# A change to a kernel

A Trainium2 kernel in raw Bass. Each change is traced through the code before it is run; then its result is given, and at the end why.

## The inputs

From the reference program:

~~~python
kernel_name = 'mk_flamingo_gated_d1_seqx_r4_4e4fe0'
~~~

The reference program's inputs, by name, type and shape:

~~~text
x: float32 [2, 1024, 256]
ctx_768: float32 [2, 64, 192]
g_xattn: float32 [1]
g_ffn: float32 [1]
L0_xattn_g_x: float32 [256]
L0_xattn_b_x: float32 [256]
L0_xattn_g_c: float32 [192]
L0_xattn_b_c: float32 [192]
L0_xattn_Wq: float32 [256, 1024]
L0_xattn_Wk: float32 [192, 1024]
L0_xattn_Wv: float32 [192, 1024]
L0_xattn_Wo: float32 [1024, 256]
L0_ffn_router_w: float32 [256, 8]
L0_ffn_router_b: float32 [8]
L0_ffn_w1: float32 [8, 256, 512]
L0_ffn_b1: float32 [8, 512]
L0_ffn_w2: float32 [8, 512, 256]
L0_ffn_b2: float32 [8, 256]
L0_ffn_sw1: float32 [2, 256, 512]
L0_ffn_sb1: float32 [2, 512]
L0_ffn_sw2: float32 [2, 512, 256]
L0_ffn_sb2: float32 [2, 256]
~~~

## The kernel

This version passes the check below. Parts that the changes do not touch are left out, as marked.

~~~python
import numpy as np
import concourse.bass as bass
from concourse import mybir
from contextlib import ExitStack
F32 = mybir.dt.float32
F32R = mybir.dt.float32r
I32 = mybir.dt.int32
U32 = mybir.dt.uint32
ALU = mybir.AluOpType
ACT = mybir.ActivationFunctionType
AX = mybir.AxisListType
P = 128
BATCH, SEQ, D = 2, 1024, 256
TOK = BATCH * SEQ
NT = TOK // P
TPB = SEQ // P
KD = D // P
# ... lines 18 to 21 left out
E, S, HID = 8, 2, 512
HC = HID // P
SHC = S * HC
TOPK = 2
SLOT_TILES = TOK * TOPK // P + E - 1
SLOTS = SLOT_TILES * P
SUB = 256
TPS = SUB // P
NSUB = TOK // SUB
EARLY = 6
PAIRS = SHC // 2
# ... lines 33 to 37 left out
GROUPS = ((0, 4), (4, 8), (8, NT))
LEAD = 4
ROW = D + 1
# ... lines 41 to 43 left out
def build(nc, x, ctx, g_xattn, g_ffn, g_x, b_x, g_c, b_c, Wq, Wk, Wv, Wo,
          router_w, router_b, w1, b1, w2, b2, sw1, sb1, sw2, sb2, out):
    st = ExitStack()
    with st:
# ... lines 48 to 54 left out
        y_tok = nc.dram_tensor("y_tok", [TOPK * TOK + SLOTS, D], F32, kind="Internal").ap()
        HT_WORDS, W_WORDS, SW_WORDS = SHC * SUB, E * HC * D, S * KD * HID
        AT_X = 0
        AT_COLS = AT_X + NT * D
        AT_Y = AT_COLS + 2 * KD * SUB
        AT_YT = AT_Y + NT * ROW
        AT_W = AT_YT + KD * TOK
        AT_SW = AT_W + 2 * W_WORDS
        AT_STEP = AT_SW + 4 * SW_WORDS
        AT_W2 = AT_STEP + 2 * SUB * 2 + 2 * HT_WORDS
        END = AT_W2 + W_WORDS
        assert AT_COLS + W_WORDS <= AT_YT + EARLY * KD * SUB
        ALIGN = 32
        origin = -(-nc.sbuf_base // ALIGN) * ALIGN
        sb("mapped", [P, END])
        def at_words(name, shape, word, dt=F32):
            return nc.alloc_sbuf_tensor_at(name, shape, dt, offset=origin + 4 * word)
        def split(name, shape, hi_word, lo_word):
            return (at_words(name + "_hi", shape, hi_word, F32R), at_words(name + "_lo", shape, lo_word, F32R))
        xs_all = at_words("xs_all", [P, NT, D], AT_X)
        y_all = at_words("y_all", [P, NT, ROW], AT_Y)
        yT = at_words("yT", [P, NT, KD, P], AT_YT)
        A_WORDS = BATCH * KD * HJ
        A = split("A", [P, BATCH, KD, HJ], AT_W, AT_W + A_WORDS)
        VW = split("VW", [P, BATCH, NPAIR, D], AT_W + 2 * A_WORDS, AT_W + 3 * A_WORDS)
        w1_raw = at_words("w1_raw", [P, E, KD, HID], AT_W)
        w1_s = split("w1", [P, E, KD, HID], AT_W + W_WORDS, AT_W)
        w2_raw = at_words("w2_raw", [P, E, HC, D], AT_W2)
        w2_s = split("w2", [P, E, HC, D], AT_COLS, AT_W2)
        sw_raw = at_words("sw_raw", [P, 2 * SW_WORDS], AT_SW + 2 * SW_WORDS)
        sw_s = split("sw", [P, 2 * SW_WORDS], AT_SW, AT_SW + 2 * SW_WORDS)
        sw1_s = [v[:, 0:SW_WORDS].rearrange("p (s k n) -> p s k n", s=S, k=KD) for v in sw_s]
        sw2_s = [v[:, SW_WORDS:].rearrange("p (m n) -> p m n", m=SHC) for v in sw_s]
        wk_sb = at_words("wk_sb", [P, KC, INNER], AT_Y)
        wv_sb = at_words("wv_sb", [P, KC, INNER], AT_Y + KC * INNER)
        wq_sb = at_words("wq_sb", [P, KD, INNER], AT_YT)
        wo_sb = at_words("wo_sb", [P, NPAIR, D], AT_YT + KD * INNER)
# ... lines 92 to 101 left out
        assert end <= AT_W + 4 * A_WORDS
        (Eb0, Eb1, half_sum, zbuf, xn_raw, xn_hi, xn_lo, pt_hi, pt_lo, ybuf, yTb, vbd), scratch = row_of(AT_STEP, [
            ("Eb0", [P, H, CTX], F32), ("Eb1", [P, H, CTX], F32), ("half_sum", [P, H, CTX // 2], F32),
            ("zbuf", [P, 2, D], F32), ("xn_raw", [P, 2, KD, P], F32), ("xn_hi", [P, 2, KD, P], F32R),
            ("xn_lo", [P, 2, KD, P], F32R), ("pt_hi", [P, NPAIR, P], F32R), ("pt_lo", [P, NPAIR, P], F32R),
            ("ybuf", [P, 2, D], F32), ("yTb", [P, 2, KD, P], F32), ("vbd", [P, NPAIR, BATCH, P], F32)])
        Eb = (Eb0, Eb1)
        NVEC, NCVEC = SHC + 2 * KD + E * HC, 2 * KC
        PADT, PADE = NT // 2, E // 2
        (zero_row, vec_rows, cvec_rows, b2_rows, st1, ones, before, iota_e_i, iota_tile_i, iota_slot_i, iota_e, iota_tile, iota_slot,
         oh, chosen, run_t0, run_t1, run_e0, run_e1, full_tile, tiles_e, start_e, tot, place, picked, pos_f, passed,
         emap_f, dif, ex, den), end = row_of(scratch, [
             ("zero_row", [P, ROW], F32), ("vec_rows", [NVEC, P], F32), ("cvec_rows", [NCVEC, CK], F32), ("b2_rows", [COPIES * GAP, D], F32),
             ("st1", [P, NT, 6], F32), ("ones", [P, P], F32),
             ("before", [P, P], F32),
             ("iota_e_i", [P, E], I32), ("iota_tile_i", [P, NT], I32), ("iota_slot_i", [P, SLOT_TILES], I32),
             ("iota_e", [P, E], F32), ("iota_tile", [P, NT], F32), ("iota_slot", [P, SLOT_TILES], F32),
             ("oh", [P, TOPK, NT, E], F32), ("chosen", [P, NT, E], F32),
# ... lines 120 to 132 left out
        early = shared_buffers("early", AT_COLS, AT_STEP)
        late = shared_buffers("late", AT_W + W_WORDS, AT_W + W_WORDS + 2 * KD * SUB)
# ... lines 135 to 167 left out
        emap = sb("emap", [P, SLOT_TILES], I32)
# ... lines 169 to 179 left out
        ld_sw, ld_w1, ld_w2 = (sem(n) for n in ("ld_sw", "ld_w1", "ld_w2"))
# ... lines 181 to 201 left out
        sw_hi_ready, sw_ready, w1_hi_ready, w1_ready, w2_hi_ready, w2_dve, w2_pool = (
            sem(n) for n in ("sw_hi_ready", "sw_ready", "w1_hi_ready", "w1_ready", "w2_hi_ready", "w2_dve", "w2_pool"))
        route, chosen_ready, count_psum, dif_ready, ex_ready, pos_ready, routed_all = (
            sem(n) for n in ("route", "chosen_ready", "count_psum", "dif_ready", "ex_ready", "pos_ready", "routed_all"))
        cols_hi, cols_ready, comb_ready, ct_psum, bias_hi, cur_ready, sh_psum, sh_raw, sh_hi, sh_lo, acc_psum, acc_free = (
            sem(n) for n in ("cols_hi", "cols_ready", "comb_ready", "ct_psum", "bias_hi", "cur_ready", "sh_psum", "sh_raw",
                             "sh_hi", "sh_lo", "acc_psum", "acc_free"))
        second_choice, scattered = sem("second_choice"), sem("scattered")
# ... lines 210 to 215 left out
        bias_psum, bias_added = sem("bias_psum"), sem("bias_added")
# ... lines 217 to 221 left out
        y_tok_tiles = y_tok[0:TOPK * TOK, :].rearrange("(k t p) d -> p k t d", k=TOPK, p=P)
        block = st.enter_context(nc.Block())
        def at(t):
            return bass.ds(t, 1)
        def peeled(t):
            return isinstance(t, int)
        STEPS = range(-LEAD, NT + 3)
        LOOP0, LOOP1 = LEAD, NT - LEAD
# ... lines 230 to 232 left out
        def attention(eng, step, before={}):
            for i in range(STEPS.start, LOOP0):
                if i in before:
                    before[i]()
                step(i, i % 2, lambda t: 0 <= t < NT, i)
            with eng.Fori(0, (LOOP1 - LOOP0) // 2) as j:
                for par in range(2):
                    step(LOOP0 + par + j * 2, par, lambda t: True, None)
            for i in range(LOOP1, STEPS.stop):
                if i in before:
# ... lines 243 to 273 stand in the diff
        def _(sp):
            sp.dma_start(ctx_sb[:, :], ctx.rearrange("b j c -> (b j) c")).then_inc(ld_ctx, 16)
            sp.dma_start(wk_sb[0:CK], Wk.rearrange("(k p) n -> p k n", p=CK)).then_inc(ld_k, 16)
# ... lines 277 to 296 left out
            sp.dma_start(x_slot_tiles.rearrange("s p d -> p s d"),
                         zero_row[:, :].unsqueeze(1).broadcast_to([P, SLOT_TILES, ROW])).then_inc(zero_filled, 16)
            sp.wait_ge(o_psum, NT)
            sp.dma_start(w1_raw[:, :, :, :], w1.rearrange("e (k p) n -> p e k n", p=P)).then_inc(ld_w1, 16)
# ... lines 301 to 303 left out
            sp.dma_start(w2_raw[:, :, :, :], w2.rearrange("e (m p) n -> p e m n", p=P)).then_inc(ld_w2, 16)
            sp.wait_ge(scattered, 16 * TOPK * NT)
            sp.wait_ge(sh_lo, EARLY * PAIRS)
# ... lines 307 to 316 left out
            sp.wait_ge(ye_psum, SLOT_TILES)
            sp.wait_ge(y_stored[0], 16 * ((SLOT_TILES + 1) // 2))
            sp.wait_ge(y_stored[1], 16 * (SLOT_TILES // 2))
# ... lines 320 to 323 left out
            with sp.Fori(0, NT // TPS) as t:
                sp.wait_ge(out_ready, t * TPS + TPS)
                tiles = bass.ds(t * TPS, TPS)
                sp.dma_start(out_rows[:, tiles, :], xs_all[:, tiles, :]).then_inc(out_stored, 16)
            sp.wait_ge(out_stored, 16 * NT // TPS)
        @block.gpsimd
        def _(pool):
# ... lines 331 to 346 left out
            nc.gpsimd.iota(iota_slot_i[:, :], [[1, SLOT_TILES]], base=0, channel_multiplier=0).then_inc(counters, 1)
            nc.gpsimd.iota(spare[:, :], [[P, SLOT_TILES]], base=TOPK * TOK, channel_multiplier=1).then_inc(counters, 1)
            nc.gpsimd.memset(comb_cur[:, :, :], 0.0).then_inc(counters, 1)
            nc.gpsimd.memset(zero_row[:, 0:D], 0.0).then_inc(zeros_ready, 1)
            nc.gpsimd.iota(zero_row[:, D:].bitcast(I32), [[1, 1]], base=TOPK * TOK + SLOTS, channel_multiplier=0
                           ).then_inc(zeros_ready, 1)
            def twice(group):
                first, end = GROUPS[group]
# ... lines 355 to 379 left out
            def step(i, par, has, fixed):
                q = 1 - par
                if has(i + 1):
                    pool.wait_ge(exp_ready, i + 2)
                    if fixed is None or i >= 0:
                        pool.wait_ge(sum_ready, i + 1)
                    nc.gpsimd.tensor_tensor(half_sum[:, :, :], Eb[q][:, :, 0:CTX // 2], Eb[q][:, :, CTX // 2:], ALU.add
                                            ).then_inc(half_ready, 1)
                if has(i - 1):
                    pool.wait_ge(mv2_ready, i)
                    nc.gpsimd.tensor_tensor(ve2[:, q:q + 1], mv2[:, q, 1:2], eps_col[:, :], ALU.add).then_inc(ve2_ready, 1)
                    pool.wait_ge(ve2_ready, i)
                    nc.gpsimd.tensor_tensor(r2[:, q:q + 1], ve2[:, q:q + 1], minus_half[:, 0:1], ALU.pow
                                            ).then_inc(r2_ready, 1)
                if has(i + 1):
                    pool.wait_ge(rcp_ready, i + 2)
                    for g in range(2):
                        heads = slice(g * H // 2, (g + 1) * H // 2)
                        nc.gpsimd.tensor_tensor(Eb[q][:, heads, :], Eb[q][:, heads, :],
                                                rinv[:, q, heads].unsqueeze(2).broadcast_to([P, H // 2, CTX]), ALU.mult
                                                ).then_inc(p_ready, 1)
                if has(i + 3):
                    pool.wait_ge(xn_hi_ready, i + 4)
                    nc.gpsimd.tensor_tensor(xn_lo[:, q, :, :], xn_raw[:, q, :, :], xn_hi[:, q, :, :].bitcast(F32),
                                            ALU.subtract).then_inc(xn_ready, 1)
                if fixed in SW_STEPS:
                    for n in SW_STEPS[fixed]:
                        piece = slice(n * SW_PIECE, (n + 1) * SW_PIECE)
                        pool.wait_ge(sw_hi_ready, n + 1)
                        nc.gpsimd.tensor_tensor(sw_s[1][:, piece], sw_raw[:, piece], sw_s[0][:, piece].bitcast(F32),
                                                ALU.subtract).then_inc(sw_ready, 1)
            (cols_h, cols_l), stage, (hT_h, hT_l) = early
            def columns_rest(c):
                pool.wait_ge(cols_hi, c + 1)
                nc.gpsimd.tensor_tensor(cols_l[:, :, :, :], yT[:, c * TPS:(c + 1) * TPS, :, :],
                                        cols_h[:, :, :, :].bitcast(F32), ALU.subtract).then_inc(cols_ready, 1)
            attention(pool, step, {-1: others, NT - 2: first_names, NT - 1: lambda: columns_rest(0)})
            for c in LATER:
                for j in range(PAIRS):
                    pool.wait_ge(sh_hi, c * PAIRS + j + 1)
                    pair = slice(2 * j, 2 * j + 2)
                    nc.gpsimd.tensor_tensor(hT_l[:, pair, :], stage[:, j % 2, :, :], hT_h[:, pair, :].bitcast(F32),
                                            ALU.subtract).then_inc(sh_lo, 1)
                columns_rest(c + 1)
# ... lines 424 to 426 left out
            for k in range(TOPK):
                if k:
                    pool.wait_ge(scattered, 16 * NT)
                    name_rows(k)
                pool.wait_ge(second_choice, k + 1)
# ... lines 432 to 439 stand in the diff
                pool.wait_ge(ye_ready, s + 1)
                nc.gpsimd.indirect_dma_start(y_tok, bass.IndirectOffsetOnAxis(ap=dest[:, s:s + 1], axis=0),
                                             ysl[:, s % 2, :], None).then_inc(y_stored[s % 2], 16)
        @block.scalar
        def _(act):
# ... lines 445 to 449 left out
            for v, n in ((sb1.rearrange("s (m p) -> (s m) p", p=P), SHC), (g_x.rearrange("(k p) -> k p", p=P), KD),
                         (b_x.rearrange("(k p) -> k p", p=P), KD), (b1.rearrange("e (m p) -> (e m) p", p=P), E * HC)):
# ... lines 452 to 455 left out
            nc.scalar.activation(cvec_col[:, :], bank[0][0:CK, 2 * P:2 * P + NCVEC], ACT.Copy).then_inc(cvec_ready, 1)
# ... lines 457 to 460 left out
            def blocks(dst, n, src, scale):
# ... lines 462 to 464 left out
                for a in range(2):
                    rows = slice(a * DH, (a + 1) * DH)
                    nc.scalar.activation(dst[rows, g * 4:(g + 1) * 4, :, a * CTX:(a + 1) * CTX], src[rows],
                                         ACT.Copy, scale=float(scale)).then_inc(kv_ready, 1)
# ... lines 469 to 472 left out
            nc.scalar.activation(vec_col[:, :], bank[7][:, 0:NVEC], ACT.Copy).then_inc(vec_ready, 1)
# ... lines 474 to 481 left out
            def values_out():
                for n in range(2):
                    blocks(vbd, 2 + n, bank[V_BANKS[n]], 1.0)
                for n, (b, c) in enumerate(VW_ORDER):
                    act.wait_ge(vw_psum, n + 1)
                    nc.scalar.activation(VW[0][:, b, c:c + 2, :],
                                         bank[VW_BANKS[n % len(VW_BANKS)]].rearrange("p (c n) -> p c n", c=2),
                                         ACT.Copy).then_inc(vw_hi, 1)
                act.wait_ge(ld_gate, 32)
                nc.scalar.activation(tg[:, :], gate[:, :], ACT.Tanh).then_inc(tg_ready, 1)
            def step(i, par, has, fixed):
# ... lines 493 to 504 left out
                if has(i + 3):
# ... lines 506 to 513 left out
                    nc.scalar.activation(xn_hi[:, q, :, :], xn_raw[:, q, :, :], ACT.Copy).then_inc(xn_hi_ready, 1)
# ... lines 515 to 520 left out
                if has(i - 1):
# ... lines 522 to 525 left out
                    nc.scalar.activation(yTb[:, q, :, :], src, ACT.Copy)
                    nc.scalar.activation(yT[:, at(i - 1), :, :].rearrange("p a k n -> p (a k) n"), src, ACT.Copy
                                         ).then_inc(yt_ready, 1)
                    nc.scalar.activation(y_all[:, at(i - 1), 0:D].rearrange("p a d -> p (a d)"), ybuf[:, q, :], ACT.Copy
                                         ).then_inc(y_kept, 1)
                if fixed in SW_STEPS:
                    act.wait_ge(ld_sw, 32)
                    for n in SW_STEPS[fixed]:
                        piece = slice(n * SW_PIECE, (n + 1) * SW_PIECE)
                        nc.scalar.activation(sw_s[0][:, piece], sw_raw[:, piece], ACT.Copy).then_inc(sw_hi_ready, 1)
            def columns(c, buffers):
                nc.scalar.activation(buffers[0][0][:, :, :, :], yT[:, bass.ds(c * TPS, TPS), :, :], ACT.Copy
                                     ).then_inc(cols_hi, 1)
            def shared(c, buffers, pairs=range(PAIRS)):
                _, stage, (hT_h, _) = buffers
                for j in pairs:
                    act.wait_ge(sh_psum, c * PAIRS + (j + 1))
                    if not (peeled(c) and c * PAIRS + j < 2):
                        act.wait_ge(sh_lo, c * PAIRS + (j - 1))
                    for u in range(2):
                        last = nc.scalar.activation(stage[:, j % 2, u, :], bank[2 + j][:, u * SUB:(u + 1) * SUB], ACT.Gelu,
                                                    bias=sb1_col[:, 2 * j + u:2 * j + u + 1])
                    last.then_inc(sh_raw, 1)
                    act.wait_ge(sh_raw, c * PAIRS + (j + 1))
                    nc.scalar.activation(hT_h[:, 2 * j:2 * j + 2, :], stage[:, j % 2, :, :], ACT.Copy).then_inc(sh_hi, 1)
            def first_columns():
                act.wait_ge(yt_ready, TPS)
                columns(0, early)
            attention(act, step, {-2: fold_out, -1: values_out, NT - 2: first_columns,
                                  NT: lambda: shared(0, early, HALVES[0]), NT + 1: lambda: shared(0, early, HALVES[1])})
            act.wait_ge(yt_ready, NT)
            columns(1, early)
            act.wait_ge(dif_ready, 1)
# ... lines 559 to 574 stand in the diff
                                     ).then_inc(xt_hi, 1)
            def output(s, par):
                act.wait_ge(ye_psum, s + 1)
# ... lines 578 to 584 stand in the diff
                    act.wait_ge(h_psum, SLOT_TILES)
                    columns(EARLY, late)
                if not peeled(s) or s >= 2:
                    output(s - 2, par)
                act.wait_ge(ht_psum, s + 1)
                act.wait_ge(b1_ready, s + 1)
                if not peeled(s) or s >= 1:
                    act.wait_ge(ht_lo, s)
                for m in range(HC):
                    last = nc.scalar.activation(hr[:, m, :], bank[4 + par][:, m * P:(m + 1) * P], ACT.Gelu,
                                                bias=b1_cur[:, par, m:m + 1])
# ... lines 596 to 608 stand in the diff
            shared(EARLY, late)
            for c in range(EARLY + 1, NSUB):
                columns(c, late)
                shared(c, late)
        @block.tensor
        def _(pe):
# ... lines 615 to 672 left out
            def step(i, par, has, fixed):
# ... lines 674 to 743 left out
            def hidden(c, buffers, pairs=range(PAIRS)):
                (cols_h, cols_l), _, _ = buffers
                pe.wait_ge(cols_ready, c + 1)
                for j in pairs:
                    if not peeled(c) or c >= 1:
                        pe.wait_ge(sh_raw, (c - 1) * PAIRS + (j + 1))
                    for u in range(2):
                        s, hc = (2 * j + u) // HC, (2 * j + u) % HC
                        n = 0
                        for w_part, x_part in ((sw1_s[0], cols_h), (sw1_s[1], cols_h), (sw1_s[0], cols_l)):
                            for k in range(KD):
                                last = nc.tensor.matmul(bank[2 + j][:, u * SUB:(u + 1) * SUB],
                                                        w_part[:, s, k, hc * P:(hc + 1) * P], x_part[:, :, k, :],
                                                        start=(n == 0), stop=(n == 3 * KD - 1))
                                n += 1
                    last.then_inc(sh_psum, 1)
            def bias_columns(c):
                pe.wait_ge(comb_ready, turn_of(c) + 1)
                for t in range(TPS):
                    last = nc.tensor.transpose(bank[0][0:COPIES * GAP, t * P:(t + 1) * P], comb_cur[:, t, :], ident[:, :])
                last.then_inc(ct_psum, 1)
            def bias_products(c, start, done):
                pe.wait_ge(cur_ready, turn_of(c) + 1)
                for t in range(TPS):
                    nc.tensor.matmul(bank[6 + t][:, 0:D], bias_w[:, t * P:(t + 1) * P], bias_rows[:, :], start=start, stop=True
                                     ).then_inc(done, 1)
            def project(c, buffers, with_bias=True):
                _, _, (hT_h, hT_l) = buffers
                def products(j, h_part, w_parts, start=False, stop=False):
                    for t in range(TPS):
                        for m in (2 * j, 2 * j + 1):
                            for w_part in w_parts:
                                last = nc.tensor.matmul(bank[6 + t][:, 0:D], h_part[:, m, t * P:(t + 1) * P], w_part[:, m, :],
                                                        start=start and m == 2 * j and w_part is w_parts[0],
                                                        stop=stop and m == 2 * j + 1)
                        if stop:
                            last.then_inc(acc_psum, 1)
                pe.wait_ge(acc_free, c * TPS + TPS)
                for j in range(PAIRS):
                    pe.wait_ge(sh_hi, c * PAIRS + (j + 1))
                    products(j, hT_h, sw2_s, start=(j == 0))
                    if j >= 1:
                        pe.wait_ge(sh_lo, c * PAIRS + j)
                        products(j - 1, hT_l, sw2_s[0:1])
                pe.wait_ge(sh_lo, c * PAIRS + PAIRS)
                products(PAIRS - 1, hT_l, sw2_s[0:1], stop=not with_bias)
                if with_bias:
                    bias_products(c, False, acc_psum)
            def hidden_first(half):
                pe.wait_ge(sw_ready, 8)
                hidden(0, early, HALVES[half])
            attention(pe, step, {-2: fold, -1: values, NT: lambda: hidden_first(0), NT + 1: lambda: hidden_first(1)})
            project(0, early, with_bias=False)
            pe.wait_ge(chosen_ready, 1)
            chosen_flat = chosen[:, :, :].rearrange("p t e -> p (t e)")
            nc.tensor.matmul(bank[0][:, 0:P], before[:, :], chosen_flat, start=True, stop=True)
# ... lines 800 to 819 stand in the diff
                    pe.wait_ge(xt_lo, s - 1)
# ... lines 821 to 828 stand in the diff
                n = 0
                for h_part, w_part in ((hr_hi, w2_s[0]), (hr_hi, w2_s[1]), (hr_lo, w2_s[0])):
                    for m in range(HC):
                        last = nc.tensor.matmul(bank[6 + par][:, 0:D], h_part[:, par, m, :],
                                                w_part[:, at(expert), m, :].rearrange("p e n -> p (e n)"),
# ... lines 834 to 841 stand in the diff
                n = 0
                for x_part, w_part in ((xsT_hi, w1_s[0]), (xsT_hi, w1_s[1]), (xsT_lo, w1_s[0])):
                    for k in range(KD):
                        last = nc.tensor.matmul(bank[2 + par][:, :], x_part[:, k, :],
                                                w_part[:, at(expert), k, :].rearrange("p e n -> p (e n)"),
                                                start=(n == 0), stop=(n == 3 * KD - 1))
                        n += 1
                last.then_inc(h_psum, 1)
                if not peeled(s) or s + 1 < SLOT_TILES:
# ... lines 851 to 859 stand in the diff
                for m in range(HC):
# ... lines 861 to 879 stand in the diff
            nc.vector.memset(b2_rows[:, :], 0.0).then_inc(rows_zeroed, 1)
            dve.wait_ge(ld_ctx, 16)
            nc.vector.bn_stats(stc[:, :], ctx_sb[:, :]).then_inc(cst_ready, 1)
# ... lines 883 to 885 left out
            nc.vector.tensor_scalar(cn[:, :], ctx_sb[:, :], mvc[:, 0:1], rc[:, 0:1], ALU.subtract, ALU.mult
                                    ).then_inc(cn_ready, 1)
            def statistics(first, end):
                for t in range(first, end):
# ... lines 890 to 892 left out
            def moments(first, end):
                for t in range(first, end):
# ... lines 895 to 903 left out
            def fold_rest():
                for n in range(8):
# ... lines 906 to 908 left out
                    part = [a[:, :, k, c * P:(c + 2) * P].rearrange("p b (c n) -> p c b n", c=2) for a in A]
                    nc.vector.tensor_tensor(part[1], bank[n % 4 + 1].rearrange("p (c b n) -> p c b n", c=2, b=BATCH),
                                            part[0].bitcast(F32), ALU.subtract).then_inc(fold_lo, 1)
                    statistics(GROUPS[1][0] + n, GROUPS[1][0] + n + 1)
                moments(*GROUPS[1])
            def values_rest():
                statistics(GROUPS[1][0] + 8, NT)
                moments(*GROUPS[2])
                for n, (b, c) in enumerate(VW_ORDER):
                    dve.wait_ge(vw_psum, n + 1)
                    dve.wait_ge(vw_hi, n + 1)
                    nc.vector.tensor_tensor(VW[1][:, b, c:c + 2, :],
                                            bank[VW_BANKS[n % len(VW_BANKS)]].rearrange("p (c n) -> p c n", c=2),
                                            VW[0][:, b, c:c + 2, :].bitcast(F32), ALU.subtract).then_inc(vw_lo, 1)
# ... lines 923 to 937 left out
            def step(i, par, has, fixed):
# ... lines 939 to 947 left out
                if has(i + 4):
# ... lines 949 to 953 left out
                    nc.vector.tensor_scalar(zbuf[:, par, :], xs_all[:, at(t), :].rearrange("p a d -> p (a d)"),
                                            mv1[:, at(t), 0:1].rearrange("p a d -> p (a d)"), r1[:, at(t)],
                                            ALU.subtract, ALU.mult).then_inc(z_ready, 1)
# ... lines 957 to 960 left out
                if has(i):
                    dve.wait_ge(pt_psum, i * 2 + 2)
                    dve.wait_ge(pt_hi_ready, i + 1)
                    nc.vector.tensor_tensor(pt_lo[:, :, :], psum[:, 6 * BANK:8 * BANK].rearrange("p (c n) -> p c n", c=NPAIR),
                                            pt_hi[:, :, :].bitcast(F32), ALU.subtract).then_inc(pt_lo_ready, 1)
# ... lines 966 to 992 left out
                if has(i + 2):
# ... lines 994 to 996 left out
                    nc.vector.tensor_tensor(Eb[par][:, :, :], scores, mx[:, par, :].unsqueeze(2).broadcast_to([P, H, CTX]),
                                            ALU.subtract).then_inc(sub_ready, 1)
# ... lines 999 to 1003 left out
            def columns_rest(c, buffers):
                cols_h, cols_l = buffers[0]
                dve.wait_ge(cols_hi, c + 1)
                nc.vector.tensor_tensor(cols_l[:, :, :, :], yT[:, bass.ds(c * TPS, TPS), :, :],
                                        cols_h[:, :, :, :].bitcast(F32), ALU.subtract).then_inc(cols_ready, 1)
            def hidden_rest(c, j, buffers):
                _, stage, (hT_h, hT_l) = buffers
                dve.wait_ge(sh_hi, c * PAIRS + (j + 1))
                pair = slice(2 * j, 2 * j + 2)
                nc.vector.tensor_tensor(hT_l[:, pair, :], stage[:, j % 2, :, :], hT_h[:, pair, :].bitcast(F32),
                                        ALU.subtract).then_inc(sh_lo, 1)
            def bias_weights(c):
                nc.vector.tensor_copy(
                    comb_cur[:, :, :].rearrange("p t (n e) -> p t n e", n=COPIES)[:, :, :, 0:BIAS_ROWS],
                    comb[:, bass.ds(c * TPS, TPS), :].unsqueeze(2).broadcast_to([P, TPS, COPIES, BIAS_ROWS])
                    ).then_inc(comb_ready, 1)
            def bias_split(c):
                dve.wait_ge(ct_psum, turn_of(c) + 1)
                nc.vector.tensor_copy(bias_w[:, :], bank[0][0:COPIES * GAP, 0:SUB]).then_inc(bias_hi, 1)
                dve.wait_ge(bias_hi, turn_of(c) + 1)
                r = slice(GAP, 2 * GAP)
                nc.vector.tensor_tensor(bias_w[r, :], bank[0][r, 0:SUB], bias_w[r, :].bitcast(F32), ALU.subtract
                                        ).then_inc(cur_ready, 1)
            def add_shared(c, t, done, there=acc_psum):
                dve.wait_ge(there, c * TPS + (t + 1))
                row = xs_all[:, at(c * TPS + t), :].rearrange("p a d -> p (a d)")
                nc.vector.scalar_tensor_tensor(row, bank[6 + t][:, 0:D], half_tg[:, 0:1], row, ALU.mult, ALU.add
                                               ).then_inc(done, 1)
# ... lines 1032 to 1038 left out
            nc.vector.tensor_tensor(dif[:, :], val[:, :, 1], val[:, :, 0], ALU.subtract).then_inc(dif_ready, 1)
# ... lines 1040 to 1067 left out
            link(nc.vector.tensor_tensor(start_e[:, :], ends, tiles_e[:, :], ALU.subtract))
            link(nc.vector.tensor_tensor(place[:, :, :], upto, tot[:, :, :], ALU.subtract))
# ... lines 1070 to 1077 left out
            link(nc.vector.tensor_tensor(passed[:, :, :], iota_slot[:, :].unsqueeze(2).broadcast_to([P, SLOT_TILES, E - 1]),
                                         ends[:, 0:E - 1].unsqueeze(1).broadcast_to([P, SLOT_TILES, E - 1]), ALU.is_ge))
            link(nc.vector.tensor_reduce(emap_f[:, :], passed[:, :, :], AX.X, ALU.add))
            link(nc.vector.tensor_copy(emap[:, :], emap_f[:, :]))
# ... lines 1082 to 1086 left out
            for k in range(TOPK):
                link(nc.vector.tensor_tensor(ohp[:, k, :, :], oh[:, k, :, :],
                                             prob[:, k, :].unsqueeze(2).broadcast_to([P, NT, E]), ALU.mult))
            link(nc.vector.memset(comb[:, :, :], 1.0))
            link(nc.vector.tensor_tensor(place[:, :, :], ohp[:, 0, :, :], ohp[:, 1, :, :], ALU.add))
            nc.vector.tensor_scalar(comb[:, :, 0:E], place[:, :, :], float(S), None, ALU.mult).then_inc(routed_all, 1)
# ... lines 1093 to 1118 stand in the diff
                nc.vector.tensor_tensor(xsT_lo[:, :, :], bank[par][:, 0:D].rearrange("p (k n) -> p k n", k=KD),
                                        xsT_hi[:, :, :].bitcast(F32), ALU.subtract).then_inc(xt_lo, 1)
            def hidden_left(s, par):
# ... lines 1122 to 1129 stand in the diff
                dve.wait_ge(h_psum, s + 1)
                nc.vector.tensor_copy(hs[:, :], bank[2 + par][:, :]).then_inc(h_ready, 1)
                if not peeled(s) or s + 1 < SLOT_TILES:
                    turned(s + 1, 1 - par)
                else:
# ... lines 1135 to 1150 stand in the diff
                    dve.wait_ge(y_loaded[t // GROUP_OUT], 16 * TOPK)
                dve.wait_ge(acc_free, min(t + 1, EARLY * TPS) + 2)
                row = xs_all[:, t, :]
                for k in range(TOPK):
                    if k:
                        dve.wait_ge(first_added, t + 1)
                    last = k == TOPK - 1 and t < LAST * TPS
# ... lines 1158 to 1161 left out
            for c in range(EARLY, NSUB):
                bias_weights(c)
                for j in range(PAIRS):
                    hidden_rest(c, j, late)
                    if j == 1:
                        bias_split(c)
# ... lines 1168 to 1170 left out
                if c < LAST:
                    columns_rest(c + 1, late)
                    for t in range(GROUP_OUT):
                        add_routed(t)
                else:
                    for t in range(GROUP_OUT + PAIRS * PER_PAIR, NT):
                        add_routed(t)
                    dve.wait_ge(both_added, TPS)
                for t in range(TPS):
                    add_shared(c, t, out_ready if c == LAST else acc_free)
# ... lines 1181 to 1198 left out
~~~

## The check

Each version is built for the chip and then run in the instruction-level simulator with its race detector on. The run must end, and the outputs must be finite and agree with the reference within bounds. A version can fail by a data race, a semaphore race, a deadlock, NaN or inf, wrong values, a read of memory that it has not written, or a refusal by the build. The simulator fills memory that was never written with NaN and refuses most reads of bytes that still belong to an earlier tile.

## Change 1, to the kernel above

~~~diff
--- before.py
+++ after.py
@@ -243,31 +243,41 @@
                     before[i]()
                 step(i, i % 2, lambda t: 0 <= t < NT, i)
         SW_PIECE = 2 * SW_WORDS // 8
-        SW_STEPS = {-2: (0, 1), -1: (2, 3), 0: (4,), 1: (5,), 2: (6,), 3: (7,)}
-        SPLIT_W1 = 2
-        W1_PER = E // (EARLY - SPLIT_W1)
+        SW_STEPS = {-2: (0, 1, 2, 3), LOOP1: (4,), LOOP1 + 1: (5,), LOOP1 + 2: (6,), LOOP1 + 3: (7,)}
+        SPLIT = 2
+        W1_FIRST, W1_PER = 2, (E - 2) // (EARLY - 2 - SPLIT)
+        W2_EARLY = range(5, 7)
+        W2_SPLIT = (*W2_EARLY, 7, 1, 2, 3, 4, 0)
+        W2_POOL, W2_DVE = (1, 3), (7, 2, 4, 0)
         LATER = (0, 1)
         HALVES = (range(0, PAIRS // 2), range(PAIRS // 2, PAIRS))
         def turn_of(c):
-            return c - len(LATER) if not peeled(c) else EARLY - 1 - len(LATER) + c if c in LATER else c
-        def shared_early(eng, step, biases):
-            with eng.Fori(SPLIT_W1, EARLY - 1) as c:
-                step(c, early, more=True)
-            for c in LATER:
-                biases(c)
-            step(EARLY - 1, early, more=False)
+            if peeled(c) and c in LATER:
+                return EARLY - 1 - len(LATER) + c
+            return c if peeled(c) and c >= EARLY - 1 else c - len(LATER)
+        def shared_early(eng, step, last):
+            step(SPLIT, slice(0, W1_FIRST), None)
+            with eng.Fori(SPLIT + 1, EARLY - 1) as c:
+                n = c - (SPLIT + 1)
+                step(c, bass.ds(n * W1_PER + W1_FIRST, W1_PER), n)
+            last()
         ROUTED0 = 5
         ROUTED1 = SLOT_TILES - 2
         UNROLL = 4
         assert (ROUTED1 - ROUTED0) % UNROLL == 0
-        def routed(eng, step):
+        def routed(eng, step, back=None):
+            def expert(t):
+                return None if back is None or peeled(t) and t < 0 else eng.value_load(emap[0:1, at(t)], min_val=0,
+                                                                                      max_val=E - 1)
             for s in range(ROUTED0):
-                step(s, s % 2)
+                step(s, s % 2, expert(s), expert(s - (back or 0)))
             with eng.Fori(0, (ROUTED1 - ROUTED0) // UNROLL) as j:
+                first = j * UNROLL + ROUTED0
+                found = [expert(first + (u - (back or 0))) for u in range(UNROLL + (back or 0))]
                 for u in range(UNROLL):
-                    step(j * UNROLL + (u + ROUTED0), (u + ROUTED0) % 2)
+                    step(j * UNROLL + (u + ROUTED0), (u + ROUTED0) % 2, found[u + (back or 0)], found[u])
             for s in range(ROUTED1, SLOT_TILES):
-                step(s, s % 2)
+                step(s, s % 2, expert(s), expert(s - (back or 0)))
         def tiles_before(s, par):
             return (s // 2) * 16 if peeled(s) else (s - par) * 8
         @block.sync
@@ -432,8 +442,8 @@
                 for t in range(NT):
                     nc.gpsimd.indirect_dma_start(x_slot, bass.IndirectOffsetOnAxis(ap=pos[:, k, t:t + 1], axis=0),
                                                  y_all[:, t, :], None).then_inc(scattered, 16)
-            for e in range(1, E, 2):
-                pool.wait_ge(w2_hi_ready, e + 1)
+            for e in W2_POOL:
+                pool.wait_ge(w2_hi_ready, W2_SPLIT.index(e) + 1)
                 nc.gpsimd.tensor_tensor(w2_s[1][:, e, :, :], w2_raw[:, e, :, :], w2_s[0][:, e, :, :].bitcast(F32),
                                         ALU.subtract).then_inc(w2_pool, 1)
             for s in range(SLOT_TILES):
@@ -559,16 +569,28 @@
             nc.scalar.activation(ex[:, :], dif[:, :], ACT.Exp).then_inc(ex_ready, 1)
             shared(1, early)
             columns(2, early)
-            def shared_step(c, buffers, more):
-                shared(c, buffers)
-                if more:
-                    columns(c + 1, buffers)
+            def shared_step(c, experts1, n):
+                shared(c, early)
+                columns(c + 1, early)
                 act.wait_ge(ld_w1, 16)
-                part = bass.ds((c - SPLIT_W1) * W1_PER, W1_PER)
-                nc.scalar.activation(w1_s[0][:, part, :, :], w1_raw[:, part, :, :], ACT.Copy).then_inc(w1_hi_ready, 1)
-            shared_early(act, shared_step, lambda c: None)
+                nc.scalar.activation(w1_s[0][:, experts1, :, :], w1_raw[:, experts1, :, :], ACT.Copy
+                                     ).then_inc(w1_hi_ready, 1)
+                if n is not None:
+                    act.wait_ge(ld_w2, 16)
+                    act.wait_ge(cols_ready, c + 1)
+                    w2_round(at(n + W2_EARLY.start))
             def w2_round(e):
                 nc.scalar.activation(w2_s[0][:, e, :, :], w2_raw[:, e, :, :], ACT.Copy).then_inc(w2_hi_ready, 1)
+            def last_early():
+                shared(EARLY - 1, early, HALVES[0])
+                act.wait_ge(cols_ready, EARLY)
+                act.wait_ge(scattered, 16 * TOPK * NT)
+                for e in W2_SPLIT[2:4]:
+                    w2_round(at(e))
+                shared(EARLY - 1, early, HALVES[1])
+                for e in W2_SPLIT[4:]:
+                    w2_round(at(e))
+            shared_early(act, shared_step, last_early)
             def turned(s, par):
                 act.wait_ge(xt_psum, s + 1)
                 nc.scalar.activation(xsT_hi[:, :, :], bank[par][:, 0:D].rearrange("p (k n) -> p k n", k=KD), ACT.Copy
@@ -578,7 +600,7 @@
                 if not peeled(s) or s >= 2:
                     act.wait_ge(y_stored[par], tiles_before(s, par))
                 nc.scalar.activation(ysl[:, par, :], bank[6 + par][:, 0:D], ACT.Copy).then_inc(ye_ready, 1)
-            def step(s, par):
+            def step(s, par, *_):
                 if not peeled(s) or s + 1 < SLOT_TILES:
                     turned(s + 1, 1 - par)
                 else:
@@ -596,13 +618,7 @@
                 last.then_inc(ht_raw, 1)
                 act.wait_ge(ht_raw, s + 1)
                 nc.scalar.activation(hr_hi[:, par, :, :], hr[:, :, :], ACT.Copy).then_inc(ht_hi, 1)
-            act.wait_ge(ld_w2, 16)
-            act.wait_ge(scattered, 16 * TOPK * NT)
-            for e in range(E // 2):
-                w2_round(e)
             turned(0, 0)
-            for e in range(E // 2, E):
-                w2_round(e)
             routed(act, step)
             for s in (SLOT_TILES - 2, SLOT_TILES - 1):
                 output(s, s % 2)
@@ -800,20 +816,26 @@
             nc.tensor.matmul(bank[1][:, 0:P], ones[:, :], chosen_flat, start=True, stop=True).then_inc(count_psum, 1)
             hidden(1, early)
             project(1, early, with_bias=False)
-            def shared_step(c, buffers, more):
+            def shared_step(c, *_, buffers=early):
                 hidden(c, buffers, HALVES[0])
                 bias_columns(c)
                 hidden(c, buffers, HALVES[1])
                 project(c, buffers)
-            def late_biases(c):
-                pe.wait_ge(acc_free, EARLY * TPS)
-                if c:
-                    pe.wait_ge(bias_added, c * TPS)
+            def last_early():
+                c = EARLY - 1
+                bias_columns(LATER[0])
+                hidden(c, early, HALVES[0])
+                pe.wait_ge(acc_free, c * TPS + TPS)
+                bias_products(LATER[0], True, bias_psum)
+                bias_columns(LATER[1])
+                hidden(c, early, HALVES[1])
+                pe.wait_ge(bias_added, TPS)
+                bias_products(LATER[1], True, bias_psum)
                 bias_columns(c)
-                bias_products(c, True, bias_psum)
+                pe.wait_ge(bias_added, 2 * TPS)
+                project(c, early)
             pe.wait_ge(b2_ready, 1)
-            shared_early(pe, shared_step, late_biases)
-            pe.wait_ge(bias_added, len(LATER) * TPS)
+            shared_early(pe, shared_step, last_early)
             def turn(s, par):
                 pe.wait_ge(xsl_loaded[par], tiles_before(s, par) + 16)
                 if not peeled(s) or s >= 2:
@@ -821,8 +843,7 @@
                 for k in range(KD):
                     last = nc.tensor.transpose(bank[par][:, k * P:(k + 1) * P], xsl[:, par, k * P:(k + 1) * P], ident[:, :])
                 last.then_inc(xt_psum, 1)
-            def give(s, par):
-                expert = pe.value_load(emap[0:1, at(s)], min_val=0, max_val=E - 1)
+            def give(s, par, expert):
                 pe.wait_ge(ht_lo, s + 1)
                 if not peeled(s) or s >= 2:
                     pe.wait_ge(ye_ready, s - 1)
@@ -834,8 +855,7 @@
                                                 start=(n == 0), stop=(n == 3 * HC - 1))
                         n += 1
                 last.then_inc(ye_psum, 1)
-            def step(s, par):
-                expert = pe.value_load(emap[0:1, at(s)], min_val=0, max_val=E - 1)
+            def step(s, par, expert, expert_before):
                 pe.wait_ge(xt_lo, s + 1)
                 if not peeled(s) or s >= 2:
                     pe.wait_ge(h_ready, s - 1)
@@ -851,9 +871,9 @@
                     turn(s + 1, 1 - par)
                 if not peeled(s) or s >= 2:
                     if peeled(s) and s == 2:
-                        pe.wait_ge(w2_dve, E // 2)
-                        pe.wait_ge(w2_pool, E // 2)
-                    give(s - 2, par)
+                        pe.wait_ge(w2_dve, len(W2_EARLY) + len(W2_DVE))
+                        pe.wait_ge(w2_pool, len(W2_POOL))
+                    give(s - 2, par, expert_before)
                 pe.wait_ge(h_ready, s + 1)
                 if not peeled(s) or s >= 2:
                     pe.wait_ge(ht_raw, s - 1)
@@ -861,19 +881,21 @@
                     last = nc.tensor.transpose(bank[4 + par][:, m * P:(m + 1) * P], hs[:, m * P:(m + 1) * P], ident[:, :])
                 last.then_inc(ht_psum, 1)
             turn(0, 0)
-            pe.wait_ge(w1_ready, EARLY - SPLIT_W1)
+            pe.wait_ge(w1_ready, EARLY - 1 - SPLIT)
             pe.wait_ge(sh_raw, EARLY * PAIRS)
             pe.wait_ge(acc_free, EARLY * TPS + 2)
-            routed(pe, step)
-            give(SLOT_TILES - 2, (SLOT_TILES - 2) % 2)
+            routed(pe, step, back=2)
+            def last_give(s):
+                give(s, s % 2, pe.value_load(emap[0:1, at(s)], min_val=0, max_val=E - 1))
+            last_give(SLOT_TILES - 2)
             hidden(EARLY, late, range(0, 1))
-            give(SLOT_TILES - 1, (SLOT_TILES - 1) % 2)
+            last_give(SLOT_TILES - 1)
             hidden(EARLY, late, range(1, PAIRS))
             bias_columns(EARLY)
             pe.wait_ge(ye_ready, SLOT_TILES)
             project(EARLY, late)
             for c in range(EARLY + 1, NSUB):
-                shared_step(c, late, False)
+                shared_step(c, buffers=late)
         @block.vector
         def _(dve):
             dve.sem_inc(acc_free, 2)
@@ -1093,26 +1115,46 @@
             dve.wait_ge(routed_all, 1)
             for t in range(TPS):
                 add_shared(1, t, acc_free)
-            def shared_step(c, buffers, more):
+            def w2_rest(e):
+                nc.vector.tensor_tensor(w2_s[1][:, e, :, :], w2_raw[:, e, :, :], w2_s[0][:, e, :, :].bitcast(F32),
+                                        ALU.subtract).then_inc(w2_dve, 1)
+            def shared_step(c, experts1, n):
                 bias_weights(c)
                 for j in range(PAIRS):
-                    hidden_rest(c, j, buffers)
+                    hidden_rest(c, j, early)
                     if j == 1:
                         bias_split(c)
-                if more:
-                    columns_rest(c + 1, buffers)
-                dve.wait_ge(w1_hi_ready, c - (SPLIT_W1 - 1))
-                part = bass.ds((c - SPLIT_W1) * W1_PER, W1_PER)
-                nc.vector.tensor_tensor(w1_s[1][:, part, :, :], w1_raw[:, part, :, :],
-                                        w1_s[0][:, part, :, :].bitcast(F32), ALU.subtract).then_inc(w1_ready, 1)
+                columns_rest(c + 1, early)
+                dve.wait_ge(w1_hi_ready, 1 if n is None else n + 2)
+                nc.vector.tensor_tensor(w1_s[1][:, experts1, :, :], w1_raw[:, experts1, :, :],
+                                        w1_s[0][:, experts1, :, :].bitcast(F32), ALU.subtract).then_inc(w1_ready, 1)
                 for t in range(TPS):
                     add_shared(c, t, acc_free)
-            def late_biases(c):
+                if n is not None:
+                    dve.wait_ge(w2_hi_ready, n + 1)
+                    w2_rest(at(n + W2_EARLY.start))
+            def last_early():
+                c = EARLY - 1
+                bias_weights(LATER[0])
+                bias_split(LATER[0])
+                bias_weights(LATER[1])
+                for j in HALVES[0]:
+                    hidden_rest(c, j, early)
+                for t in range(TPS):
+                    add_shared(LATER[0], t, bias_added, bias_psum)
+                bias_split(LATER[1])
                 bias_weights(c)
+                for j in HALVES[1]:
+                    hidden_rest(c, j, early)
+                for t in range(TPS):
+                    add_shared(LATER[1], t, bias_added, bias_psum)
                 bias_split(c)
+                for e in W2_DVE[:-1]:
+                    dve.wait_ge(w2_hi_ready, W2_SPLIT.index(e) + 1)
+                    w2_rest(at(e))
                 for t in range(TPS):
-                    add_shared(c, t, bias_added, bias_psum)
-            shared_early(dve, shared_step, late_biases)
+                    add_shared(c, t, acc_free)
+            shared_early(dve, shared_step, last_early)
             def turned(s, par):
                 dve.wait_ge(xt_hi, s + 1)
                 nc.vector.tensor_tensor(dest[:, at(s)], xsl[:, par, D:].bitcast(I32), spare[:, at(s)], ALU.min)
@@ -1122,8 +1164,7 @@
                 dve.wait_ge(ht_hi, s + 1)
                 nc.vector.tensor_tensor(hr_lo[:, par, :, :], hr[:, :, :], hr_hi[:, par, :, :].bitcast(F32), ALU.subtract
                                         ).then_inc(ht_lo, 1)
-            def step(s, par):
-                expert = dve.value_load(emap[0:1, at(s)], min_val=0, max_val=E - 1)
+            def step(s, par, expert, _):
                 if not peeled(s) or s >= 2:
                     dve.wait_ge(ht_raw, s - 1)
                 nc.vector.tensor_copy(b1_cur[:, par, :], b1_col[:, bass.ds(expert * HC, HC)]).then_inc(b1_ready, 1)
@@ -1135,16 +1176,11 @@
                     columns_rest(EARLY, late)
                 if not peeled(s) or s >= 1:
                     hidden_left(s - 1, 1 - par)
-            def w2_rest(e):
-                dve.wait_ge(w2_hi_ready, e + 1)
-                nc.vector.tensor_tensor(w2_s[1][:, e, :, :], w2_raw[:, e, :, :], w2_s[0][:, e, :, :].bitcast(F32),
-                                        ALU.subtract).then_inc(w2_dve, 1)
-            for e in range(0, E // 2, 2):
-                w2_rest(e)
             turned(0, 0)
-            for e in range(E // 2, E, 2):
-                w2_rest(e)
-            routed(dve, step)
+            for e in W2_DVE[-1:]:
+                dve.wait_ge(w2_hi_ready, W2_SPLIT.index(e) + 1)
+                w2_rest(at(e))
+            routed(dve, step, back=0)
             hidden_left(SLOT_TILES - 1, (SLOT_TILES - 1) % 2)
             def add_routed(t):
                 if t % GROUP_OUT == 0:
~~~

### Trace

1. Inventory, in diff order.
- SW_STEPS moves `sw` pieces 4..7 to steps 12..15. The w1 split becomes 2+3+3 experts, and W2_SPLIT/W2_POOL/W2_DVE are new. `turn_of`, `shared_early` and `routed` are rewritten, the last with expert registers loaded up front.
- Pool: w2 low parts for experts 1 and 3.
- ACT: `shared_step` adds `w2_round` for experts 5 and 6; `last_early` splits 7, 1, 2, 3, 4, 0. The old w2 block before and after `turned(0, 0)` goes, with its waits on `ld_w2` and `scattered`.
- PE: `last_early` puts the late biases (banks 0, 6, 7) between the halves of `hidden(5)`. Wait counts change on w1_ready, w2_dve and w2_pool.
- DVE: matching `last_early`, plus `w2_rest` in the loop.

2. SW pieces. ACT and pool both walk 0,1,2,3 at step -2 and then one piece each at steps 12..15, in order, so `sw_hi_ready, n + 1` matches. `hidden_first` waits `sw_ready, 8` at NT=16, after step 15 on pool. ACT's `ld_sw, 32` wait was already used at step -2. Consistent.

3. w1. W1_PER = 6//2 = 3. Step 2 takes experts 0..1, c=3 takes 2..4, c=4 takes 5..7: all 8. DVE waits w1_hi_ready 1, 2, 3, and PE waits `w1_ready, EARLY - 1 - SPLIT` = 3. The counts agree.

4. Turns. c=2 gives 0; loop c=3,4 gives 1,2; LATER 0,1 give 3,4; c=5 gives 5; c=6,7 give 6,7. This is the order of `bias_weights` on DVE and `bias_columns` on PE.

5. Could `last_early` deadlock or clash on banks 6/7? acc_free starts at 2 and is 12 after c=0..4. PE waits 12 and then issues `bias_products(0, True, bias_psum)`. DVE has already done `bias_split(0)`, and reads bank 6+t after bias_psum 1, 2. PE waits `bias_added` 2 before the products of c=1; DVE then waits bias_psum 3, 4. PE waits bias_added 4 before `project(5)`. DVE's `add_shared(5)` waits acc_psum 11, 12. `bias_w` is rewritten by `bias_split(1)` only after DVE waited bias_psum 2, and by `bias_split(5)` only after 4. `comb_cur` is rewritten only after the matching ct_psum wait. PE's `bias_columns(1)` needs comb_ready 5, which DVE issues before `hidden_rest`, so no cycle arises. Each product is closed by the wait named.

6. w2 counts. Hi order is 5,6,7,1,2,3,4,0. DVE loop waits are 1 (expert 5) and 2 (expert 6); then 7 waits 3, 2 waits 5, 4 waits 7, 0 waits 8. Pool: expert 1 waits 4, expert 3 waits 6. Totals are w2_dve 2+4=6 and w2_pool 2, as PE expects before its first `give`. DVE runs `turned(0, 0)` before expert 0; ACT has issued all rounds before its own `turned(0, 0)`, so xt_hi still arrives.

7. Expert registers. For PE, back=2: `found` holds experts first-2..first+3; step u takes found[u+2] and found[u]. At s=0,1 `expert(s-2)` is None and no give is made. For DVE, back=0: found[u]. ACT passes None into `*_`. PE's loads come after its acc_free 14 wait, which follows routing on DVE. Right indices.

8. Memory under w2's hi half, which is written much earlier now. `w2_s = split("w2", ..., AT_COLS, AT_W2)`; one expert is HC*D = 4*256 = 1024 words. Relative to AT_COLS:
- early columns: 0..1024 (2*KD*SUB);
- y_all: 1024..5136 (NT*ROW = 16*257 = 4112);
- yT: from 5136, chunk c being 512 words, so chunk 3 ends at 7184 and chunk 5 at 8208.
Expert 0 is 0..1024, 1..4 cover 1024..5120, 5 is 5120..6144, 6 is 6144..7168, 7 is 7168..8192.

9. Is yT dead when each expert lands on it? Expert 5 touches chunks 0 and 1, and is written at c=3 after `act.wait_ge(cols_ready, c + 1)` = 4, so chunks 0..3 are split. Expert 6 touches chunks 1..3 and is written at c=4 after cols_ready 5. Expert 7 touches chunks 3..5 and is written after cols_ready 6. Expert 0 covers the early columns: ACT first runs `shared(5, HALVES[1])`, whose sh_psum 24 wait covers PE's last read of them. yT and the columns are safe.

10. Is y_all dead? Experts 1..4 come after `act.wait_ge(scattered, 16 * TOPK * NT)` in `last_early`. Expert 5 begins at 5120 while y_all ends at 5136: 16 words overlap. Tile 15 of y_all is 1024+15*257 = 4879..5136, so the shared words are its columns 241..256, the last being the row name at column D.

11. Who reads those words? Pool's `nc.gpsimd.indirect_dma_start(x_slot, ..., y_all[:, t, :], None).then_inc(scattered, 16)` at t=15, for k=0 and again for k=1. Pool also calls `name_rows(k)` after `scattered, 16 * NT`; its body is left out. The k=1 scatter of tile 15 is the last of 32.

12. What orders ACT's write of expert 5 after it? Before `w2_round(at(n + W2_EARLY.start))` at n=0 the waits are ld_w1 16, ld_w2 16, cols_ready 4 and those in `shared(3)`: sh_psum, sh_lo, sh_raw.
- cols_ready 4 is DVE's `columns_rest(3)`, after routed_all on DVE; that shows the routing was computed, not that a scatter finished.
- sh_lo and sh_psum there come from DVE and PE; no printed line of either on this path waits on `scattered`.
- ld_w2 comes from SP's load, and SP's `sp.wait_ge(scattered, 16 * TOPK * NT)` stands after that load. Lines 301-303 before it are left out, but a full scattered wait there would make that one redundant.
The removed code waited `scattered, 16 * TOPK * NT` before any w2 round; the moved round for expert 5 lost it.

13. Can pool's issue order help? No. Per the Trainium skill's DMA page, only the full completion semaphore shows a DMA is done; ACT has not seen it. Pool must also finish 16 scatters before issuing the second 16, while ACT at c=3 is free to run. A read of y_all tile 15 and the write of w2 hi expert 5 are unordered on the same SBUF bytes. If the write wins, columns 241..255 and the row name are corrupted as well.

14. Expert 6 (6144..7168) lies wholly beyond 5136, so it has no such fault. Its low half, like expert 5's, goes in place over w2_raw after the hi copy.

15. Weighing: semaphore counts, turns, bank handovers and register indices hold. The one open access is expert 5's hi write over the last 16 words of y_all, with no wait on the scatters. Wrong values would be a consequence, but the unordered pair exists on every schedule, so a race report is expected first. The residual doubt is the unprinted SP lines.

Verdict before the run: it fails with a data race (chance of passing: 10 in 100).

### Result

The version failed with a data race.

~~~text
RaceCondition: Single-core race (core 0)
WRITE(w2_hi_60) without proper synchronization with prior op READ(y_all_50) that updates scattered to 256, but this WRITE only waited on scattered >= 0. The prior op is SDMA packets on SWDGE queue 0 (qPoolDynamic) engines 0,1,2,3,4,5,6,7,8,9,10,11,12,13,14,15 (#15 on engine 0).
Prior Instruction I-531 :  PL DMACopy out=[dt.float32@x_slot_set:[[257, 4992], [1, 257]]] in=[dt.float32@y_all_50_set+3855:[[4112, 128], [1, 257]], dt.int32@pos_set+15:[[32, 128], [1, 1]], R[Pool_last_index_529]] queue=qPoolDynamic mode=Copy oob_is_err=True cce_op=AluOpType.bypass single_packet=False ant_dge_precooked=False  update:S[scattered]+=16
Current Instruction I-1266 : ACT Activation out=[dt.float32r@w2_hi_60_set:R[Activation_tmp_1264][[8192, 128], [1, 1024]]] in=[dt.float32@w2_raw_59_set:R[Activation_tmp_1262][[8192, 128], [1, 1024]], 0, 1, 0] func=ActivationFunctionType.Copy  update:S[w2_hi_ready]++1
~~~

## Trying a fix

Steps 10 to 13 found it: `WRITE(w2_hi_60)` is expert 5's high half, `READ(y_all_50)` the scatter of tile 15 (+3855 = 15 * 257). Expert 5 must start at `AT_YT`; the assert's slack of 8208 - 8192 = 16 words allows exactly that shift, keeping the early round.

~~~diff
--- before.py
+++ after.py
@@ -81,5 +81,5 @@
         w1_s = split("w1", [P, E, KD, HID], AT_W + W_WORDS, AT_W)
         w2_raw = at_words("w2_raw", [P, E, HC, D], AT_W2)
-        w2_s = split("w2", [P, E, HC, D], AT_COLS, AT_W2)
+        w2_s = split("w2", [P, E, HC, D], AT_YT + EARLY * KD * SUB - W_WORDS, AT_W2)
         sw_raw = at_words("sw_raw", [P, 2 * SW_WORDS], AT_SW + 2 * SW_WORDS)
         sw_s = split("sw", [P, 2 * SW_WORDS], AT_SW, AT_SW + 2 * SW_WORDS)
~~~

Expert 5 now covers 5136..6160, yT chunks 0 and 1; expert 6 covers chunks 2 and 3, expert 7 chunks 4 and 5, each behind its `cols_ready` wait. Expert 0 gains 16 words of `y_all`, but follows the full `scattered` wait. The end, 8208, stops before chunk 6. No count or wait changes. A left-out buffer in the shifted words, or a second fault hidden by the first, remains possible; a pass is likely. Chance of passing: 85 in 100.

The patched version passed the check.

The run confirms that the one-line shift passes the check; a chip was not tried. The patch cures the fault by ending the overlap, adds no wait and gives up only the 16 spare words. "Expert 5 must start at `AT_YT`" is too strong: a full `scattered` wait before that round would order the pair too. Only the forecast's doubt concerns left-out lines. The printed code shows no second place to mend.

## Why change 1 failed

The deciding rule is the Trainium skill's DMA page: only the full completion semaphore shows that a DMA has finished. Before the change, `act.wait_ge(scattered, 16 * TOPK * NT)` stood ahead of every `w2_round`, so the overhang was harmless. On a chip the scatter could send overwritten values or row names (not run).

The trace in hindsight. The forecast before the run was right: step 10 found the 16-word overlap and step 12 the missing order. Step 12 left a doubt over unprinted SP lines, and step 11 over `name_rows`; "only waited on scattered >= 0" settles the first. The second stays open, since its body is not printed, but the reported pair does not need it. Step 11 named both choices' scatters; the message reports the first-choice one. Step 1 is wrong in one detail: only `bias_products(LATER[0], True, bias_psum)` and `bias_columns(LATER[1])` stand between the halves of `hidden(5)`, while `bias_columns(LATER[0])` comes before the first half and `bias_products(LATER[1], True, bias_psum)` after the second. The verdict does not rest on it. The patched version keeps the waits, turns and registers cleared in steps 2 to 7.

To carry over. When a round is moved ahead of a semaphore wait into memory shared by address, compute each piece's word range against every neighbour, since even a 16-word overhang onto a buffer that a DMA still reads is a race unless the write is ordered after that read; here a wait on that DMA's completion, direct or through another engine that has waited, or a placement that ends the overhang would serve.
